# A change to a kernel

A Trainium2 kernel in raw Bass. Each change is traced through the code before it is run; then its result is given, and at the end why.

## The inputs

From the reference program:

~~~python
kernel_name = 'mk_conv_preact_d2_conv_nchw48_2c24cf'
~~~

The reference program's inputs, by name, type and shape:

~~~text
x: float32 [2, 48, 512, 512]
L0_conv_qkv_w: float32 [144, 48, 1, 1]
L0_conv_dw_w: float32 [144, 1, 3, 3]
L0_conv_proj_w: float32 [48, 48, 1, 1]
L0_conv_temperature: float32 [8, 1, 1]
L1_conv_down_w: float32 [48, 48, 5]
L1_conv_down_b: float32 [48]
L1_conv_right_w: float32 [48, 48, 5]
L1_conv_right_b: float32 [48]
L1_conv_left_w: float32 [48, 48, 5]
L1_conv_left_b: float32 [48]
~~~

## The kernel

This version passes the check below. Parts that the changes do not touch are left out, as marked.

~~~python
from contextlib import ExitStack
import concourse.bass as bass
from concourse import mybir
F32 = mybir.dt.float32
F32R = mybir.dt.float32r
ALU = mybir.AluOpType
ACT = mybir.ActivationFunctionType
AX = mybir.AxisListType
B, C, H, W = 2, 48, 512, 512
HEADS = 8
HC = C // HEADS
N = 4
TOK = W // N
# ... lines 14 to 19 stand in the diff
NB = T // N
W2 = W // 2
K = 5
GN_EPS = 1e-5
WAYS = ("down", "up", "right", "left")
# ... lines 25 to 31 left out
def x1_row(t):
    return NP * (t % N // 2) + 2 * (t // N) + t % 2
def program(nc, x, wqkv, dwqkv, projT, temp, down_w, down_b, right_w, right_b, left_w, left_b,
            gstat, gsel, g112, ident, order, out):
    def dram(name, shape):
# ... lines 37 to 45 stand in the diff
            return whole.enter_context(nc.semaphore(name))
# ... lines 47 to 58 stand in the diff
            x1_stats = until_scan("x1_stats", [PP, B, G * NP, 6])
            attT = until_scan("attT", [128, B, NV, 2 * HD])
            eye = until_scan("eye", [TOK, TOK])
# ... lines 62 to 64 left out
            attention(nc, sem, x, wqkv, dwqkv, gstat, gsel, g112, ident, weights, eye, g112_sb, sumsq, ones, gram_sb,
                      v_blocks, scan_high, scan_low, scan_bias, scan_params)
            attention_weights_and_mix(nc, sem, sumsq, ones, gram_sb, temp, eye, order, x, projT, attT, v_blocks, x1_scan, x1_stats, x1_mv)
        scans(nc, sem, scan_high, scan_low, scan_bias, x1_mv, g112_sb, x1_scan, d_rows, u_cols, r_cols, l_rows)
# ... lines 69 to 75 left out
def attention(nc, sem, x, wqkv, dwqkv, gstat, gsel, g112, ident, weights, eye, g112_sb, sumsq, ones, gram_sb,
# ... lines 77 to 81 left out
    EDGE = 64
    CH, FM = 2048, 512
    SLOTS = 4
# ... lines 85 to 93 left out
    with ExitStack() as inner:
            def sbi(name, shape, dt=F32):
                return inner.enter_context(nc.sbuf_tensor(name, shape, dt))
            def psum(name, shape):
                return inner.enter_context(nc.psum_tensor(name, shape, F32))
            tap_high = sbi("tap_high", [128, B, 3, QKV], F32R)
            tap_low = sbi("tap_low", [128, B, 3, QKV], F32R)
# ... lines 101 to 107 stand in the diff
            var, root, scale = sbi("var", [128, 2]), sbi("root", [128, 2]), sbi("scale", [128, 2])
            gstat_sb, gsel_sb = sbi("gstat_sb", [128, 128]), sbi("gsel_sb", [128, 2, 128])
            w1 = sbi("w1", [128, 2, QKV])
            dw, dwe = sbi("dw", [128, 3, QKV]), sbi("dwe", [128, 2, QKV])
            tap_f, edge_f = sbi("tap_f", [128, 3, QKV]), sbi("edge_f", [128, 2, QKV])
# ... lines 113 to 129 left out
            chunk = [sem(f"chunk{s}") for s in range(SLOTS)]
            chunk_used = [sem(f"chunk_used{s}") for s in range(SLOTS)]
# ... lines 132 to 134 left out
            mean_ready, group_mean, mv_ready, group_mv = sem("mean_ready"), sem("group_mean"), sem("mv_ready"), sem("group_mv")
            stat_taken, var_ready, root_ready = sem("stat_taken"), sem("var_ready"), sem("root_ready")
# ... lines 137 to 164 left out
            with nc.Block() as block:
# ... lines 166 to 242 left out
                def _(act):
# ... lines 244 to 276 left out
                    def group(b, g, first=False, last=False):
                        for i in range(NB):
# ... lines 279 to 287 left out
                            if to_b < B:
# ... lines 289 to 293 left out
                                if not (first and i == 0):
                                    act.wait_ge(conv_done[b], N * n)
# ... lines 296 to 313 left out
                    def take_root(b):
                        act.wait_ge(var_ready, b + 1)
                        nc.scalar.activation(root[:], var[:], ACT.Sqrt).then_inc(root_ready, 1)
# ... lines 317 to 328 stand in the diff
                    act.wait_ge(negmean_ready, 1)
                    arrive(0, 0, 0)
                    act.wait_ge(top_filled[0][0], 1)
# ... lines 332 to 441 left out
                def _(v):
                    steps = [0]
                    def link(ins):
                        steps[0] += 1
                        ins.then_inc(dv_step, 1)
                        v.wait_ge(dv_step, steps[0])
# ... lines 448 to 451 left out
                    def small_stats(g, i, half):
# ... lines 453 to 456 left out
                        ins = nc.vector.bn_stats(stats[:, bass.ds(2 * n + half, 1), :], xs1[:, s, half * FM:(half + 1) * FM])
                        if half == 1:
                            ins.then_inc(small_used[s], 1)
                    def own_means():
                        link(nc.vector.bn_aggr(mv[:], stats[:]))
                        nc.vector.tensor_copy(diff[:], mv[:, 0:1]).then_inc(mean_ready, 1)
                    def add_spread(b):
                        v.wait_ge(group_mean, b + 1)
                        ins = nc.vector.tensor_tensor(diff[:], mv[:, 0:1], ps_mean, ALU.subtract)
                        ins.then_inc(stat_taken, 1)
                        v.wait_ge(stat_taken, 2 * b + 1)
                        link(nc.vector.tensor_tensor(diff[:], diff[:], diff[:], ALU.mult))
                        nc.vector.tensor_tensor(mv[:, 1:2], mv[:, 1:2], diff[:], ALU.add).then_inc(mv_ready, 1)
                    def row_stats(b):
                        v.wait_ge(group_mv, b + 1)
                        sel = ps_sel.rearrange("p (l two) -> p l two", two=2)
                        nc.vector.tensor_scalar(var[:], sel[:, :, 1], GN_EPS, None, ALU.add).then_inc(var_ready, 1)
                        nc.vector.tensor_copy(mean0[:, :, b], sel[:, :, 0]).then_inc(stat_taken, 1)
                        v.wait_ge(stat_taken, 2 * b + 2)
                        nc.vector.tensor_scalar(negmean0[:, :, b], mean0[:, :, b], -1.0, None, ALU.mult).then_inc(negmean_ready, 1)
                    def scaled_taps(b):
                        v.wait_ge(var_ready, b + 1)
# ... lines 479 to 481 left out
                        link(nc.vector.tensor_scalar(edge_f[:], dwe[:], scale[:, 1:2], None, ALU.mult))
                        nc.vector.tensor_copy(tap_high[:, b], tap_f[:])
                        link(nc.vector.tensor_copy(edge_high[:, b], edge_f[:]))
                        nc.vector.tensor_tensor(tap_low[:, b], tap_f[:], tap_high[:, b], ALU.subtract)
# ... lines 486 to 493 stand in the diff
                    nc.vector.memset(zero_row[:], 0.0).then_inc(zero_ready, 1)
                    nc.vector.memset(ones[:], 1.0)
                    nc.vector.memset(sumsq[:], 0.0).then_inc(sums_clear, 1)
                    for s in range(SLOTS):
# ... lines 498 to 502 left out
                    for d in range(2):
                        ins = nc.vector.tensor_tensor(dwe[:, d], dwe[:, d], w1[:, 1], ALU.mult)
# ... lines 505 to 509 left out
                    for s in range(SLOTS):
                        v.wait_ge(chunk_used[s], NCH // SLOTS)
# ... lines 512 to 516 left out
                    def fill_top(b, s):
# ... lines 518 to 520 left out
                        for at in (0, W - 2):
                            ins = nc.vector.tensor_copy(raw_edge[:, s, :, at:at + 1].rearrange("p r one -> p (r one)"),
# ... lines 523 to 619 left out
def attention_weights_and_mix(nc, sem, sumsq, ones, gram_sb, temp, eye, order, x, projT, attT, v_blocks, x1_scan, x1_stats, x1_mv):
# ... lines 621 to 624 left out
    with ExitStack() as ctx:
        def sb(name, shape):
            return ctx.enter_context(nc.sbuf_tensor(name, shape, F32))
        def psum(name, shape):
            return ctx.enter_context(nc.psum_tensor(name, shape, F32))
# ... lines 630 to 649 left out
        scaled, spread, negmax, exped = sem("diag_ready"), sem("spread"), sem("negmax"), sem("exped")
# ... lines 651 to 667 left out
        with nc.Block() as block:
# ... lines 669 to 874 left out
            def _(v):
                n = [0]
                def link(ins):
                    n[0] += 1
                    ins.then_inc(step, 1)
                    v.wait_ge(step, n[0])
# ... lines 881 to 908 left out
                def sums(b, g, s, pair):
                    j = G * b + g
                    bank, low, q = 2 * (pair % 2), pair // 2, pair % 2
# ... lines 912 to 917 left out
                def stats(b, g, s, low, last):
                    j = G * b + g
                    v.wait_ge(summed, N * j + 2 * low + 2)
                    for q in range(2):
                        for half in range(2):
                            ins = nc.vector.bn_stats(x1_stats[:, b, bass.ds(NP * g + 4 * low + 2 * q + half, 1), :],
                                                     scan_t[:, s, q, N * half + low:N * half + N:2])
                    if last and low == 1:
                        ins.then_inc(stats_done, 1)
# ... lines 927 to 936 left out
                for b in range(B):
# ... lines 938 to 942 left out
                    for s in range(2):
                        whole(b, G - 2 + s, s, last=s == 1)
# ... lines 945 to 988 stand in the diff
        def convs0(way):
            return (W - 1) * WAYS.index(way)
        def arriving(way, s):
            return lines[IN[way]][:, s if way == "down" else 1 - s]
        def leaving(way, s):
# ... lines 994 to 1020 stand in the diff
                    engine.wait_ge(skipped_in, 16)
            elif k == 0:
                engine.wait_ge(loaded[way][s], landed(way, g, s))
# ... lines 1024 to 1035 stand in the diff
            @block.sync
            def _(sp):
# ... lines 1038 to 1120 stand in the diff
                    store_up(G - 2 + s, s)
                every_store("up")
                load_right(1, 1)
                with sp.Fori(1, G // 2) as i:
# ... lines 1125 to 1135 left out
                        store_left(2 * i + s - 2, s)
                for s in range(2):
                    store_left(G - 2 + s, s)
# ... lines 1139 to 1163 stand in the diff
                            high_products(way, g, k + 1)
# ... lines 1165 to 1176 stand in the diff
                    with pe.Fori(1, G // 2 - 1) as i:
                        steps(way, 2 * i)
                    steps(way, G - 2, last=True)
            @block.vector
            def _(v):
                n = [0]
                def link(ins):
                    n[0] += 1
                    ins.then_inc(gn1_step, 1)
                    v.wait_ge(gn1_step, n[0])
                nc.vector.tensor_copy(mean[:], mv[:, :, 0]).then_inc(mean_ready, 1)
# ... lines 1188 to 1238 stand in the diff
                        steps(way, 2 * i)
                    steps(way, G - 2, last=True)
# ... lines 1241 to 1323 stand in the diff
    with ExitStack() as ctx:
        def sb(name, shape):
            return ctx.enter_context(nc.sbuf_tensor(name, shape, F32))
        xt = sb("fin_x", [FP, 2, 2, 2, NP, W2])
        lt = sb("fin_l", [FP, 2, 2, W // T, NP, T])
        o_t = sb("fin_out", [FP, 2, T, W])
        x_in = [sem(f"fin_x_in{s}") for s in range(2)]
        l_in = [sem(f"fin_l_in{s}") for s in range(2)]
        added = sem("fin_added")
        stored = [sem(f"fin_stored{s}") for s in range(2)]
# ... lines 1334 to 1336 left out
        with nc.Block() as block:
            @block.sync
            def _(sp):
                def load(j, s):
                    sp.dma_start(xt[:, s].rearrange("p q f t w -> p (q f t w)"),
                                 x_runs[bass.ds(j, 1)].rearrange("j p f -> (j p) f")).then_inc(x_in[s], 16)
                    sp.dma_start(lt[:, s].rearrange("p r c h t -> p (r c h t)"),
                                 l_runs[bass.ds(j, 1)].rearrange("j p f -> (j p) f")).then_inc(l_in[s], 16)
# ... lines 1345 to 1351 left out
            def _(act):
# ... lines 1353 to 1359 left out
                for s in range(2):
                    act.wait_ge(stored[s], 16 * (NCH // 2))
            @block.vector
            def _(v):
                def add(j, s, first):
                    v.wait_ge(x_in[s], 8 * (j - s) + 16)
                    v.wait_ge(l_in[s], 8 * (j - s) + 16)
                    if not first:
                        v.wait_ge(stored[s], 8 * (j - s))
                    for r in range(2):
                        for q in range(2):
                            for f in range(2):
                                ins = nc.vector.tensor_tensor(
# ... lines 1373 to 1375 left out
                    ins.then_inc(added, 1)
# ... lines 1377 to 1381 left out
def constants():
    import numpy as np
    parts = 128 // 16
    group = np.arange(128) // parts
    same = (group[:, None] == group[None, :]).astype(np.float32) / np.float32(parts)
    chan = np.arange(C) // GROUP
# ... lines 1388 to 1400 stand in the diff
        turn = 2 * (dx % 2) + dx // 2
        to = 2 * (N * low + turn) + (upper if turn % 2 == 0 else 1 - upper)
        for c in range(HC):
            order[HC * s + c, HC * to + c] = 1.0
# ... lines 1405 to 1420 left out
    for way in ("down", "right", "left"):
# ... lines 1422 to 1431 left out
~~~

## The check

Each version is built for the chip and then run in the instruction-level simulator with its race detector on. The run must end, and the outputs must be finite and agree with the reference within bounds. A version can fail by a data race, a semaphore race, a deadlock, NaN or inf, wrong values, a read of memory that it has not written, or a refusal by the build. The simulator fills memory that was never written with NaN and refuses most reads of bytes that still belong to an earlier tile.

## Change 1, to the kernel above

~~~diff
--- before.py
+++ after.py
@@ -14,6 +14,7 @@
 HD = HC * N * N
 ODD = 64
 PP = ODD + C
+SC = 2 * C
 T = 16
 G = H // T
 NP = T // 2
@@ -37,9 +38,9 @@
         return nc.dram_tensor(name, shape, F32).ap()
     v_blocks = dram("v_blocks", (B, G, 128, NV, NB * TOK))
     x1_scan = dram("x1_scan", (B, C, G * RUN))
-    d_rows = dram("d_rows", (G, PP, T, B, W2))
-    u_cols = dram("u_cols", (G, PP, B, H // 2, T))
-    r_cols = dram("r_cols", (G, PP, T, B, H // 2))
+    d_rows = dram("d_rows", (G, SC, T, B * W2))
+    u_cols = dram("u_cols", (G, 2, C, 2, G, NP * 2 * B * N))
+    r_cols = dram("r_cols", (G, SC, T, B * W2))
     l_rows = dram("l_rows", (B, C, G, 2, W // T, NP, T))
     with ExitStack() as whole:
         def sem(name):
@@ -47,12 +48,12 @@
         def keep(name, shape, dt=F32):
             return whole.enter_context(nc.sbuf_tensor(name, shape, dt))
         weights = ((down_w, down_b), (right_w, right_b), (left_w, left_b))
-        scan_high = keep("scan_high", [PP, len(weights), 3, PP], F32R)
-        scan_low = keep("scan_low", [PP, len(weights), 3, PP], F32R)
-        scan_bias = keep("scan_bias", [PP, len(weights)])
+        scan_high = keep("scan_high", [128, len(weights), 4, SC], F32R)
+        scan_low = keep("scan_low", [128, len(weights), 3, SC], F32R)
+        scan_bias = keep("scan_bias", [SC, len(weights)])
         scan_params = sem("scan_params")
         x1_mv = keep("x1_mv", [PP, B, 2])
-        g112_sb = keep("g112_sb", [PP, PP])
+        g112_sb = keep("g112_sb", [PP, PP + SC])
         with ExitStack() as before_scan:
             def until_scan(name, shape, dt=F32):
                 return before_scan.enter_context(nc.sbuf_tensor(name, shape, dt))
@@ -101,7 +102,7 @@
             edge_high = sbi("edge_high", [128, B, 2, QKV], F32R)
             edge_low = sbi("edge_low", [128, B, 2, QKV], F32R)
             mean0, negmean0 = sbi("mean0", [128, 2, B]), sbi("negmean0", [128, 2, B])
-            scan_taps = sbi("scan_taps", [PP, len(weights), 3, PP])
+            scan_taps = sbi("scan_taps", [SC, len(weights), 3, SC])
             xs = sbi("xs", [128, SLOTS, CH])
             stats = sbi("stats", [128, NCH * PER, 6])
             mv, diff = sbi("mv", [128, 2]), sbi("diff", [128, 1])
@@ -317,12 +318,12 @@
                     act.wait_ge(cleared, 1)
                     for n, (taps, bias) in enumerate(weights):
                         for r in range(2):
-                            act.dma_start(scan_bias[ODD * r:ODD * r + C, n:n + 1], bias).then_inc(scan_params, 16)
+                            act.dma_start(scan_bias[C * r:C * r + C, n:n + 1], bias).then_inc(scan_params, 16)
                             for shift in range(3):
                                 for q in range(2):
                                     k = 2 * (shift - 1) + r - q + K // 2
                                     if 0 <= k < K:
-                                        act.dma_start(scan_taps[ODD * r:ODD * r + C, n, shift, ODD * q:ODD * q + C],
+                                        act.dma_start(scan_taps[C * r:C * r + C, n, shift, C * q:C * q + C],
                                                       taps[k]).then_inc(scan_params, 16)
                     take_root(0)
                     act.wait_ge(tiles_clear, 1)
@@ -486,8 +487,13 @@
                         nc.vector.tensor_tensor(edge_low[:, b], edge_f[:], edge_high[:, b], ALU.subtract).then_inc(taps_ready, 1)
                     def split_scan_taps():
                         v.wait_ge(scan_params, 16 * 3 * (2 * K + 2))
-                        link(nc.vector.tensor_copy(scan_high[:], scan_taps[:]))
-                        nc.vector.tensor_tensor(scan_low[:], scan_taps[:], scan_high[:], ALU.subtract)
+                        rows, spare = slice(0, SC), slice(SC, 128)
+                        nc.vector.tensor_copy(scan_high[rows, :, 3], scan_taps[:, :, 1])
+                        link(nc.vector.tensor_copy(scan_high[rows, :, 0:3], scan_taps[:]))
+                        link(nc.vector.tensor_tensor(scan_low[rows], scan_taps[:], scan_high[rows, :, 0:3], ALU.subtract))
+                        for tile, at, first, shift in ((scan_low, 0, 32, 1), (scan_low, 1, 32, 2), (scan_high, 0, 64, 1),
+                                                       (scan_high, 1, 64, 2), (scan_high, 2, 0, 2), (scan_high, 3, 0, 1)):
+                            nc.vector.tensor_copy(tile[spare, :, at], scan_low[first:first + 32, :, shift])
                     nc.vector.memset(scan_taps[:], 0.0)
                     nc.vector.memset(scan_bias[:], 0.0)
                     nc.vector.memset(dwe[:], 0.0).then_inc(cleared, 1)
@@ -945,44 +951,46 @@
                     v.wait_ge(stats_done, b + 1)
                     nc.vector.bn_aggr(x1_mv[:, b], x1_stats[:, b])
 def scans(nc, sem, w_hi, w_lo, b_sb, mv, g112_sb, x1_scan, d_rows, u_cols, r_cols, l_rows):
-    LP = W2
-    RING = 16
-    LEAD = 4
+    LQ = W2 // 2
+    ROWS, SPARE = slice(0, SC), slice(SC, 128)
+    X, Y = 0, 1
     LAG = 2
-    AHEAD = 2
-    HIS, LOS, SLOTS = 4, 2, 4
+    ACT_AHEAD = 2
+    DVE_AHEAD = 4
+    HIS, LOS, SLOTS = 4, 2, 8
     TAPS_OF = {"down": 0, "up": 0, "right": 1, "left": 2}
+    ACT_SEEDS, DVE_SEEDS = 0, 1
     IN = {"down": 0, "up": 1, "right": 1, "left": 0}
     LOADS = {"down": 4, "up": 2, "right": 1, "left": 1}
-    STORES = {"down": 1, "up": 2, "right": 1, "left": 4}
+    STORES = {"down": 1, "up": 4, "right": 1, "left": 4}
     KEPT = {"down": (0, 0), "up": (1, 1), "right": (1, 0), "left": (1, 1)}
-    FIRST_RIGHT = 1 + 2 * B
+    FIRST_RIGHT = 1 + 2 * 4
     with ExitStack() as ctx:
         def sb(name, shape, dt=F32):
             return ctx.enter_context(nc.sbuf_tensor(name, shape, dt))
-        def psum(name):
-            return ctx.enter_context(nc.psum_tensor(name, [PP, SLOTS, B, LP], F32))
-        lines = [sb(f"lines{n}", [PP, 2, T * B * LP]) for n in range(2)]
-        skipped = sb("skipped", [PP, B, LP])
-        hi = sb("hi", [PP, HIS, B, LP + 2], F32R)
-        lo = sb("lo", [PP, LOS, B, LP + 2], F32R)
-        ring = sb("ring", [PP, RING, B, LP])
-        gn1_scale, gn1_bias = sb("gn1_scale", [PP, B]), sb("gn1_bias", [PP, B])
-        mean, var, root = sb("gn1_mean", [PP, B]), sb("gn1_var", [PP, B]), sb("gn1_root", [PP, B])
-        off, gm = sb("gn1_off", [PP, B]), sb("gn1_gm", [PP, B])
-        down_shift = sb("down_shift", [PP, B])
-        ps, gn_ps = psum("scan_ps"), ctx.enter_context(nc.psum_tensor("gn1_ps", [PP, 2, B], F32))
-        edges_clear, between_clear = sem("edges_clear"), sem("between_clear")
+        lines = [sb(f"lines{n}", [SC, 2, T * B * W2]) for n in range(2)]
+        skipped = sb("skipped", [SC, B * W2])
+        hi = sb("hi", [128, HIS, 2, B, LQ + 2], F32R)
+        lo = sb("lo", [128, LOS, 2, B, LQ + 2], F32R)
+        gn1_scale, gn1_bias = sb("gn1_scale", [SC, B]), sb("gn1_bias", [SC, B])
+        mean, spread = sb("gn1_mean", [PP, B]), sb("gn1_spread", [PP, B])
+        off, gm = sb("gn1_off", [PP, B]), sb("gn1_gm", [SC, B])
+        var, root = sb("gn1_var", [SC, B]), sb("gn1_root", [SC, B])
+        down_shift = sb("down_shift", [SC, B])
+        banks = ctx.enter_context(nc.psum_tensor("scan_ps", [PP, SLOTS, 2, B, LQ], F32))
+        ps = banks[ROWS]
+        gn_ps = banks[:, 0, 0, 0, 0:3 * B].rearrange("p (a b) -> p a b", b=B)
+        edges_clear = sem("edges_clear")
         mean_ready, group_mean, var_ready, group_var = (
             sem("gn1_mean_ready"), sem("gn1_group_mean"), sem("gn1_var_ready"), sem("gn1_group_var"))
         sum_ready, root_ready, scale_ready, gn1_step = (
             sem("gn1_sum_ready"), sem("gn1_root_ready"), sem("gn1_scale_ready"), sem("gn1_step"))
         slots_set, conv_done, low_done = sem("slots_set"), sem("conv_done"), sem("low_done")
-        hi_ready, state_done, lo_ready = sem("hi_ready"), sem("state_done"), sem("lo_ready")
-        seeded = {way: sem(f"{way}_seeded") for way in WAYS}
+        hi_ready, state_done, lo_ready, pool_spare = sem("hi_ready"), sem("state_done"), sem("lo_ready"), sem("pool_spare")
+        act_seeded = {way: sem(f"{way}_act_seeded") for way in WAYS}
+        dve_seeded = {way: sem(f"{way}_dve_seeded") for way in WAYS}
         loaded = {way: [sem(f"{way}_loaded{s}") for s in range(2)] for way in WAYS}
         stored = {way: [sem(f"{way}_stored{s}") for s in range(2)] for way in WAYS}
-        laid = {way: sem(f"{way}_laid") for way in ("up", "left")}
         skipped_in, first_right = sem("skipped_in"), sem("first_right")
         def states0(way):
             return W * WAYS.index(way)
@@ -994,27 +1002,30 @@
             return lines[1 - IN[way]][:, s]
         def landed(way, g, s):
             return 8 * LOADS[way] * (g - s) + 16 * LOADS[way] * (1 - KEPT[way][s])
-        def line(way, s, k, kept=False):
+        def line(way, s, k, b, kept=False):
             if way == "down":
-                return arriving(way, s).rearrange("p (b t n) -> p b t n", b=B, t=T)[:, :, x1_row(k)]
+                row = arriving(way, s).rearrange("p (b t n) -> p b t n", b=B, t=T)[:, b, x1_row(k)]
+                return row.rearrange("p (m x) -> p x m", x=2)
             if way == "right":
-                return arriving(way, s).rearrange("p (b n t) -> p b n t", b=B, t=T)[:, :, :, k]
-            at = T - 1 - k
+                q, x, m = k % 2, k // 2 % 2, k // 4
+                tile = arriving(way, s).rearrange("p (q u j y x b m) -> p q y b (u j) x m", q=2, u=G, j=4, y=2, x=2, b=B)
+                return tile[:, q, :, b, :, x, m]
+            rows, at = arriving(way, s), T - 1 - k
             if kept and way == "up":
                 back = T * s + k
                 if back == 2 * T - 1:
-                    return skipped[:]
+                    return skipped[:].rearrange("p (x b m) -> p x b m", x=2, b=B)[:, :, b]
                 if back:
-                    s, at = (back + 1) // T, T - 1 - (back + 1) % T
-            return arriving(way, s).rearrange("p (t b n) -> p t b n", b=B, t=T)[:, at]
-        def state(way, s, k):
-            if way in laid:
-                return ring[:, RING - 1 - k % RING]
-            return leaving(way, s).rearrange("p (t b n) -> p t b n", b=B, t=T)[:, k % T]
+                    rows, at = arriving(way, (back + 1) // T), T - 1 - (back + 1) % T
+            return rows.rearrange("p (t x b m) -> p t x b m", t=T, x=2, b=B)[:, at, :, b]
         def high_of(k):
-            return hi[:, k % HIS, :, 1:LP + 1]
+            return hi[ROWS, k % HIS, :, :, 1:LQ + 1]
         def low_of(k):
-            return lo[:, k % LOS, :, 1:LP + 1]
+            return lo[ROWS, k % LOS, :, :, 1:LQ + 1]
+        def spare_of(tile, x):
+            return tile[SPARE, x, :, 1:LQ + 1]
+        def odd_rows(k, at):
+            return hi[at:at + 128 - SC, k % HIS, Y, :, 1:LQ + 1]
         def arrived(engine, way, g, s, k, kept):
             if kept and KEPT[way][s]:
                 if way == "up" and s == 1 and k == T - 1:
@@ -1024,12 +1035,15 @@
         def slot_free(engine, way, g, k, kept):
             if not (way == "down" and kept and k < SLOTS):
                 engine.wait_ge(lo_ready, states0(way) + T * g + k - SLOTS + 1)
+        def await_seeds(engine, way, n):
+            engine.wait_ge(act_seeded[way], n)
+            engine.wait_ge(dve_seeded[way], n)
         def high_free(engine, way, g, k, first):
             if not (way == "down" and first and k < HIS):
                 engine.wait_ge(state_done, states0(way) + T * g + k - HIS + 1)
         def load_down(queue, g, s, q):
             for b in range(B):
-                queue.dma_start(arriving("down", s)[ODD * q:ODD * q + C].rearrange("p (b x) -> p b x", b=B)[:, b],
+                queue.dma_start(arriving("down", s)[C * q:C * q + C].rearrange("p (b x) -> p b x", b=B)[:, b],
                                 x1_groups(x1_scan, b)[:, bass.ds(g, 1), q].rearrange("c g f t n -> c (g f t n)")
                                 ).then_inc(loaded["down"][s], 16)
         with nc.Block() as block:
@@ -1038,83 +1052,81 @@
                 def one(t, g):
                     return t[bass.ds(g, 1)]
                 def load_up(g, s, last=False):
-                    rows = arriving("up", s).rearrange("p (t x) -> p t x", t=T)
-                    here = one(d_rows, g * -1 + (G - 1)).rearrange("g p t b n -> (g p) t (b n)")
-                    before = one(d_rows, G - 1 if last else g * -1 + (G - 2)).rearrange("g p t b n -> (g p) t (b n)")
+                    rows = arriving("up", s).rearrange("p (t n) -> p t n", t=T)
+                    here = one(d_rows, g * -1 + (G - 1)).rearrange("g p t n -> (g p) t n")
+                    before = one(d_rows, G - 1 if last else g * -1 + (G - 2)).rearrange("g p t n -> (g p) t n")
                     sp.dma_start(rows[:, 1:T], here[:, 0:T - 1]).then_inc(loaded["up"][s], 16)
                     sp.dma_start(rows[:, 0:1], before[:, T - 1:T]).then_inc(loaded["up"][s], 16)
                 def load_right(g, s):
-                    sp.dma_start(arriving("right", s), one(u_cols, g).rearrange("g p b h t -> (g p) (b h t)")
+                    sp.dma_start(arriving("right", s), one(u_cols, g).rearrange("g r c q u n -> (g r c) (q u n)")
                                  ).then_inc(loaded["right"][s], 16)
                 def load_left(g, s):
-                    sp.dma_start(arriving("left", s), one(r_cols, g * -1 + (G - 1)).rearrange("g p t b n -> (g p) (t b n)")
+                    sp.dma_start(arriving("left", s), one(r_cols, g * -1 + (G - 1)).rearrange("g p t n -> (g p) (t n)")
                                  ).then_inc(loaded["left"][s], 16)
                 def consumed(way, g):
-                    sp.wait_ge(seeded[way], T * g - T)
+                    sp.wait_ge(hi_ready, states0(way) + T * g - T)
+                def written(way, g):
+                    sp.wait_ge(state_done, states0(way) + T * g + T)
                 def store_rows(way, dst, g, s):
-                    sp.wait_ge(state_done, states0(way) + T * g + T)
-                    sp.dma_start(one(dst, g).rearrange("g p a b c -> (g p) (a b c)"), leaving(way, s)).then_inc(stored[way][s], 16)
-                def all_laid(way, g):
-                    sp.wait_ge(laid[way], (T // LEAD) * g + T // LEAD)
+                    written(way, g)
+                    sp.dma_start(one(dst, g).rearrange("g p t n -> (g p) (t n)"), leaving(way, s)).then_inc(stored[way][s], 16)
                 def store_up(g, s):
-                    for b in range(B):
-                        tile = leaving("up", s).rearrange("p (b c x) -> p b c x", b=B, c=W // T)[:, b]
-                        sp.dma_start(u_cols[:, :, b, bass.ds(g * -NP + NP * (G - 1), NP)].rearrange("c p h t -> p c (h t)"),
-                                     tile).then_inc(stored["up"][s], 16)
+                    for q in range(2):
+                        tile = leaving("up", s)[C * q:C * q + C].rearrange("p (r c n) -> p r c n", r=2, c=W // T)
+                        for r in range(2):
+                            sp.dma_start(u_cols[:, r, :, q, bass.ds(g * -1 + (G - 1), 1)].rearrange("g c u n -> c g (u n)"),
+                                         tile[:, r]).then_inc(stored["up"][s], 16)
                 def store_left(g, s):
-                    all_laid("left", g)
+                    written("left", g)
                     for b in range(B):
                         for r in range(2):
-                            tile = leaving("left", s)[ODD * r:ODD * r + C].rearrange("p (b g x) -> p b g x", b=B, g=G)[:, b]
+                            tile = leaving("left", s)[C * r:C * r + C].rearrange("p (b g x) -> p b g x", b=B, g=G)[:, b]
                             sp.dma_start(l_rows[b, :, :, r, bass.ds(g * -1 + (G - 1), 1)].rearrange("c g w h t -> c g (w h t)"),
                                          tile).then_inc(stored["left"][s], 16)
                 def every_store(way):
                     for s in range(2):
                         sp.wait_ge(stored[way][s], 16 * STORES[way] * (G // 2))
                 def first_columns():
-                    return arriving("right", 0).rearrange("p (b h t) -> p b h t", b=B, t=T)
+                    return arriving("right", 0).rearrange("p (q u n) -> p q u n", q=2, u=G)
                 def hand_on(s):
-                    all_laid("up", G - 2 + s)
-                    rest = leaving("up", s).rearrange("p (b c h t) -> p b c h t", b=B, c=W // T, t=T)
-                    for b in range(B):
-                        sp.dma_start(first_columns()[:, b, NP * (1 - s):NP * (2 - s)].rearrange("p h t -> p (h t)"),
-                                     rest[:, b, 0].rearrange("p h t -> p (h t)")).then_inc(first_right, 16)
-                for s in range(2):
-                    sp.wait_ge(between_clear, s + 1)
+                    written("up", G - 2 + s)
+                    for q in range(2):
+                        rest = leaving("up", s)[C * q:C * q + C].rearrange("p (r c n) -> p r c n", r=2, c=W // T)
+                        for r in range(2):
+                            sp.dma_start(first_columns()[C * r:C * r + C, q, 1 - s], rest[:, r, 0]).then_inc(first_right, 16)
+                for s in range(2):
                     load_down(sp, s, s, 0)
                 with sp.Fori(1, G // 2) as i:
                     for s in range(2):
                         consumed("down", 2 * i + s)
-                        for q in range(2):
-                            load_down(sp, 2 * i + s, s, q)
+                        load_down(sp, 2 * i + s, s, 0)
                         store_rows("down", d_rows, 2 * i + s - 2, s)
                 for s in range(2):
                     store_rows("down", d_rows, G - 2 + s, s)
                 for s in range(2):
                     sp.wait_ge(stored["down"][s], 16 * (G // 2 - 1))
-                sp.dma_start(skipped[:].rearrange("p b n -> p (b n)"),
-                             one(d_rows, G - 3)[:, :, T - 1].rearrange("g p b n -> (g p) (b n)")).then_inc(skipped_in, 16)
+                sp.dma_start(skipped[:], one(d_rows, G - 3)[:, :, T - 1].rearrange("g p n -> (g p) n")).then_inc(skipped_in, 16)
                 every_store("down")
                 for s in range(2):
                     consumed("up", 2 + s)
                     load_up(2 + s, s)
-                    all_laid("up", s)
+                    written("up", s)
                     store_up(s, s)
                 with sp.Fori(2, G // 2 - 1) as i:
                     for s in range(2):
                         consumed("up", 2 * i + s)
                         load_up(2 * i + s, s)
-                        all_laid("up", 2 * i + s - 2)
+                        written("up", 2 * i + s - 2)
                         store_up(2 * i + s - 2, s)
                 for s in range(2):
                     consumed("up", G - 2 + s)
                     load_up(G - 2 + s, s, last=s == 1)
-                    all_laid("up", G - 4 + s)
+                    written("up", G - 4 + s)
                     store_up(G - 4 + s, s)
-                sp.wait_ge(seeded["up"], T * (G - 1))
+                consumed("up", G)
                 for s in range(2):
                     sp.wait_ge(stored["up"][s], 16 * STORES["up"] * (G // 2 - 1))
-                sp.dma_start(first_columns()[:, :, 2 * NP:], one(u_cols, 0)[:, :, :, 2 * NP:].rearrange("g p b h t -> (g p) b h t")
+                sp.dma_start(first_columns()[:, :, 2:], one(u_cols, 0)[:, :, :, :, 2:].rearrange("g r c q u n -> (g r c) q u n")
                              ).then_inc(first_right, 16)
                 for s in range(2):
                     hand_on(s)
@@ -1139,25 +1151,34 @@
                 every_store("left")
             @block.tensor
             def _(pe):
-                def slot(k):
-                    return ps[:, k % SLOTS]
+                def half(way, k, x, taps, at, of, x_in, shift, rows=ROWS):
+                    return nc.tensor.matmul(ps[:, k % SLOTS, x], taps[rows, TAPS_OF[way], at], of[rows, x_in, :, shift:shift + LQ],
+                                            start=False, stop=False, skip_group_check=True)
                 def high_products(way, g, k):
-                    pe.wait_ge(seeded[way], T * g + k + 1)
+                    high = hi[:, (k - 1) % HIS]
+                    await_seeds(pe, way, T * g + k + 1)
                     pe.wait_ge(hi_ready, states0(way) + T * g + k)
-                    for shift in range(3):
-                        last = nc.tensor.matmul(slot(k), w_hi[:, TAPS_OF[way], shift], hi[:, (k - 1) % HIS, :, shift:shift + LP],
-                                                start=False, stop=False, skip_group_check=True)
-                    last.then_inc(conv_done, 1)
+                    nc.tensor.matmul(ps[:, k % SLOTS], w_hi[ROWS, TAPS_OF[way], 1], high[ROWS, :, :, 1:LQ + 1],
+                                     start=False, stop=False, skip_group_check=True)
+                    half(way, k, X, w_hi, 0, high, Y, 0)
+                    half(way, k, Y, w_hi, 0, high, X, 1)
+                    half(way, k, X, w_hi, 2, high, Y, 1)
+                    half(way, k, Y, w_hi, 2, high, X, 2).then_inc(conv_done, 1)
                 def low_products(way, g, k):
+                    high, low, every = hi[:, (k - 1) % HIS], lo[:, (k - 1) % LOS], slice(0, 128)
                     pe.wait_ge(hi_ready, states0(way) + T * g + k + 1)
-                    for shift in range(3):
-                        nc.tensor.matmul(slot(k), w_lo[:, TAPS_OF[way], shift], hi[:, (k - 1) % HIS, :, shift:shift + LP],
-                                         start=False, stop=False, skip_group_check=True)
+                    half(way, k, Y, w_lo, 0, high, X, 1, every)
+                    half(way, k, X, w_lo, 0, high, Y, 0)
+                    half(way, k, X, w_lo, 1, high, X, 1, every)
+                    half(way, k, Y, w_lo, 2, high, X, 2)
+                    pe.wait_ge(pool_spare, states0(way) + T * g + k)
                     pe.wait_ge(lo_ready, states0(way) + T * g + k)
-                    for shift in range(3):
-                        last = nc.tensor.matmul(slot(k), w_hi[:, TAPS_OF[way], shift], lo[:, (k - 1) % LOS, :, shift:shift + LP],
-                                                start=False, stop=shift == 2, skip_group_check=True)
-                    last.then_inc(low_done, 1)
+                    half(way, k, Y, w_hi, 0, low, X, 1, every)
+                    half(way, k, X, w_hi, 0, low, Y, 0)
+                    half(way, k, X, w_hi, 1, low, X, 1, every)
+                    half(way, k, Y, w_hi, 3, low, Y, 1, every)
+                    half(way, k, X, w_hi, 2, low, Y, 1, every)
+                    half(way, k, Y, w_hi, 2, low, X, 2).then_inc(low_done, 1)
                 def steps(way, g, first=False, last=False):
                     for k in range(2 * T):
                         if not (last and k == 2 * T - 1):
@@ -1165,12 +1186,14 @@
                         if not (first and k == 0):
                             low_products(way, g, k)
                 pe.wait_ge(mean_ready, 1)
-                nc.tensor.matmul(gn_ps[:, 0, 0:B], g112_sb[:], mean[:], start=True, stop=True).then_inc(group_mean, 1)
+                nc.tensor.matmul(gn_ps[:, 0], g112_sb[:, 0:PP], mean[:], start=True, stop=True)
+                nc.tensor.matmul(gn_ps[ROWS, 1], g112_sb[:, PP:PP + SC], mean[:], start=True, stop=True).then_inc(group_mean, 1)
                 pe.wait_ge(var_ready, 1)
-                nc.tensor.matmul(gn_ps[:, 1, 0:B], g112_sb[:], var[:], start=True, stop=True).then_inc(group_var, 1)
+                nc.tensor.matmul(gn_ps[ROWS, 2], g112_sb[:, PP:PP + SC], spread[:], start=True, stop=True).then_inc(group_var, 1)
                 pe.wait_ge(edges_clear, 1)
+                pe.wait_ge(sum_ready, 1)
                 for j in range(SLOTS):
-                    nc.tensor.matmul(slot(j), w_hi[:, 0, 0], hi[:, 0, :, 0:LP], start=True, stop=False, skip_group_check=True
+                    nc.tensor.matmul(ps[:, j], w_hi[ROWS, 0, 0], hi[ROWS, 0, :, :, 0:LQ], start=True, stop=False, skip_group_check=True
                                      ).then_inc(slots_set, 1)
                 for way in WAYS:
                     steps(way, 0, first=True)
@@ -1188,51 +1211,52 @@
                 nc.vector.memset(hi[:].bitcast(F32), 0.0)
                 nc.vector.memset(lo[:].bitcast(F32), 0.0).then_inc(edges_clear, 1)
                 v.wait_ge(group_mean, 1)
-                link(nc.vector.tensor_copy(gm[:], gn_ps[:, 0, 0:B]))
-                link(nc.vector.tensor_tensor(off[:], mean[:], gm[:], ALU.subtract))
+                link(nc.vector.tensor_copy(gm[:], gn_ps[ROWS, 1]))
+                link(nc.vector.tensor_tensor(off[:], mean[:], gn_ps[:, 0], ALU.subtract))
                 link(nc.vector.tensor_tensor(off[:], off[:], off[:], ALU.mult))
-                nc.vector.tensor_tensor(var[:], mv[:, :, 1], off[:], ALU.add).then_inc(var_ready, 1)
+                nc.vector.tensor_tensor(spread[:], mv[:, :, 1], off[:], ALU.add).then_inc(var_ready, 1)
                 v.wait_ge(group_var, 1)
-                nc.vector.tensor_scalar(var[:], gn_ps[:, 1, 0:B], GN_EPS, None, ALU.add).then_inc(sum_ready, 1)
+                nc.vector.tensor_scalar(var[:], gn_ps[ROWS, 2], GN_EPS, None, ALU.add).then_inc(sum_ready, 1)
                 v.wait_ge(root_ready, 1)
                 inverse_root(nc, link, gn1_scale[:], var[:], root[:])
                 link(nc.vector.scalar_tensor_tensor(gn1_bias[:], gm[:], -1.0, gn1_scale[:], ALU.mult, ALU.mult))
                 nc.vector.tensor_scalar(down_shift[:], gn1_bias[:], b_sb[:, 0:1], None, ALU.add).then_inc(scale_ready, 1)
+                v.wait_ge(scale_ready, 1)
                 def seed(way, g, s, k, kept=False, bare=False):
                     arrived(v, way, g, s, k % T, kept)
                     slot_free(v, way, g - s, k, kept)
-                    to, of = ps[:, k % SLOTS], line(way, s, k % T, kept)
+                    b = DVE_SEEDS
+                    to, of = ps[:, k % SLOTS, :, b], line(way, s, k % T, b, kept)
                     if way == "down":
                         shift = gn1_bias if bare else down_shift
-                        for b in range(B):
-                            ins = nc.vector.tensor_scalar(to[:, b], of[:, b], gn1_scale[:, b:b + 1], shift[:, b:b + 1], ALU.mult, ALU.add)
+                        ins = nc.vector.tensor_scalar(to, of, gn1_scale[:, b:b + 1], shift[:, b:b + 1], ALU.mult, ALU.add)
                     elif bare:
                         ins = nc.vector.tensor_copy(to, of)
                     else:
                         ins = nc.vector.tensor_scalar(to, of, b_sb[:, TAPS_OF[way]:TAPS_OF[way] + 1], None, ALU.add)
-                    ins.then_inc(seeded[way], 1)
+                    ins.then_inc(dve_seeded[way], 1)
                 def steps(way, g, first=False, last=False):
                     for k in range(2 * T):
                         done = states0(way) + T * g + k
                         v.wait_ge(hi_ready, done + 1)
+                        nc.vector.tensor_copy(spare_of(lo[:, k % LOS], Y), odd_rows(k, 0))
                         if not (first and k == 0):
                             v.wait_ge(low_done, convs0(way) + T * g + k)
                         if not (way == "down" and first and k < LOS):
                             v.wait_ge(state_done, done - LOS + 1)
                         nc.vector.tensor_tensor(low_of(k), ps[:, k % SLOTS], high_of(k), ALU.subtract).then_inc(lo_ready, 1)
-                        ahead = k + AHEAD
+                        ahead = k + DVE_AHEAD
                         if ahead < 2 * T:
                             seed(way, g + ahead // T, ahead // T, ahead, first)
                         elif not last:
                             seed(way, g + ahead // T, ahead // T - 2, ahead - 2 * T)
                 v.wait_ge(slots_set, SLOTS)
-                v.wait_ge(scale_ready, 1)
                 for way in WAYS:
-                    if way in laid:
+                    if way == "right":
+                        v.wait_ge(first_right, 16 * FIRST_RIGHT)
+                    elif way in ("up", "left"):
                         v.wait_ge(state_done, states0(way))
-                    elif way == "right":
-                        v.wait_ge(first_right, 16 * FIRST_RIGHT)
-                    for k in range(AHEAD):
+                    for k in range(DVE_AHEAD):
                         seed(way, 0, 0, k, True, k == 0)
                     steps(way, 0, first=True)
                     with v.Fori(1, G // 2 - 1) as i:
@@ -1241,83 +1265,95 @@
             @block.gpsimd
             def _(pool):
                 def room(way, g, s, k, kept):
-                    if way in laid:
-                        if k % LEAD == 0 and not (kept and T * s + k < RING):
-                            pool.wait_ge(laid[way], (T // LEAD) * g + k // LEAD - (RING // LEAD - 1))
-                    elif k == 0:
+                    if k == 0:
                         if not kept:
                             pool.wait_ge(stored[way][s], 8 * STORES[way] * (g - s))
                         elif way == "right":
                             pool.wait_ge(stored["up"][s], 16 * STORES["up"] * (G // 2))
-                def steps(way, g, kept=False):
+                def state(way, s, k):
+                    high, low = high_of(k), low_of(k)
+                    if way == "up":
+                        r, h = (T - 1 - k % T) % 2, (T - 1 - k % T) // 2
+                        tile = leaving(way, s).rearrange("p (r c h x b m) -> p r h (x b) c m", r=2, c=W // T, h=NP, x=2, b=B)
+                        return (tile[:, r, h], high.rearrange("p x b (c m) -> p (x b) c m", c=W // T),
+                                low.rearrange("p x b (c m) -> p (x b) c m", c=W // T))
+                    if way == "left":
+                        tile = leaving(way, s).rearrange("p (b m x t) -> p x b m t", b=B, x=2, t=T)
+                        return tile[..., T - 1 - k % T], high, low
+                    return leaving(way, s).rearrange("p (t x b m) -> p t x b m", t=T, x=2, b=B)[:, k % T], high, low
+                def spare(k):
+                    nc.gpsimd.tensor_copy(spare_of(lo[:, k % LOS], X), odd_rows(k, 64)).then_inc(pool_spare, 1)
+                def steps(way, g, first=False, last=False):
                     for k in range(2 * T):
-                        s = k // T
-                        room(way, g + s, s, k % T, kept)
-                        pool.wait_ge(hi_ready, states0(way) + T * g + k + 1)
+                        s, has_next = k // T, not (last and k == 2 * T - 1)
+                        room(way, g + s, s, k % T, first)
+                        pool.wait_ge(hi_ready, states0(way) + T * g + k + 1 + has_next)
                         pool.wait_ge(lo_ready, states0(way) + T * g + k + 1)
-                        nc.gpsimd.tensor_tensor(state(way, s, k), high_of(k), low_of(k), ALU.add).then_inc(state_done, 1)
-                for s in range(2):
-                    nc.gpsimd.memset(arriving("down", s)[32:64], 0.0).then_inc(between_clear, 1)
-                pool.wait_ge(between_clear, 2)
+                        to, high, low = state(way, s, k)
+                        nc.gpsimd.tensor_tensor(to, high, low, ALU.add).then_inc(state_done, 1)
+                        if has_next:
+                            spare(k + 1)
                 for way in WAYS:
-                    steps(way, 0, True)
-                    with pool.Fori(1, G // 2) as i:
+                    pool.wait_ge(hi_ready, states0(way) + 1)
+                    spare(0)
+                    steps(way, 0, first=True)
+                    with pool.Fori(1, G // 2 - 1) as i:
                         steps(way, 2 * i)
+                    steps(way, G - 2, last=True)
             @block.scalar
             def _(act):
-                def lay(way, s, k, j):
-                    b, m = (j // 4, j % 4) if way == "up" else (j // 2, j % 2)
-                    at = RING - LEAD - k % RING
-                    if way == "left":
-                        to = leaving(way, s).rearrange("p (b n t) -> p b n t", b=B, t=T)[:, b, :, T - LEAD - k + 2 * m:T - LEAD - k + 2 * m + 2]
-                        return nc.scalar.copy(to, ring[:, at + 2 * m:at + 2 * m + 2, b].rearrange("p t n -> p n t"))
-                    r, q = m // 2, m % 2
-                    h = (T - LEAD - k) // 2
-                    tile = leaving(way, s).rearrange("p (b c h m q) -> p b h c m q", b=B, c=W // T, h=NP, q=2)
-                    rows = ring[ODD * q:ODD * q + C, at + r:at + LEAD:2, b]
-                    return nc.scalar.copy(tile[ODD * r:ODD * r + C, b, h:h + LEAD // 2, :, :, q],
-                                          rows.rearrange("p t (c m) -> p t c m", c=W // T))
-                def lay_block(way, g, s, k, at, of):
-                    n_ops = 8 if way == "up" else 4
-                    if at == 0 and k == 0 and not (isinstance(g, int) and g < 2):
-                        act.wait_ge(stored[way][s], 8 * STORES[way] * (g - s))
-                    if at == 0:
-                        act.wait_ge(state_done, states0(way) + T * g + k + LEAD)
-                    for j in range((n_ops * at + of - 1) // of, (n_ops * (at + 1) + of - 1) // of):
-                        ins = lay(way, s, k, j)
-                        if j == n_ops - 1:
-                            ins.then_inc(laid[way], 1)
-                def behind(way, g, k):
-                    at = k - LAG - LEAD - (k - LAG) % LEAD
-                    gone, s = (g + at // T, at // T) if at >= 0 else (g - 1, 1)
-                    for half in range(2):
-                        lay_block(way, gone, s, at % T, 2 * ((k - LAG) % LEAD) + half, 2 * LEAD)
+                def seed(way, g, s, k, kept=False, bare=False):
+                    arrived(act, way, g, s, k % T, kept)
+                    act.wait_ge(dve_seeded[way], T * (g - s) + k + 1)
+                    b = ACT_SEEDS
+                    to, of = ps[:, k % SLOTS, :, b], line(way, s, k % T, b, kept)
+                    if way == "down":
+                        shift = gn1_bias if bare else down_shift
+                        ins = nc.scalar.activation(to, of, ACT.Identity, bias=shift[:, b:b + 1], scale=gn1_scale[:, b:b + 1])
+                    elif bare:
+                        ins = nc.scalar.copy(to, of)
+                    else:
+                        ins = nc.scalar.activation(to, of, ACT.Identity, bias=b_sb[:, TAPS_OF[way]:TAPS_OF[way] + 1], scale=1.0)
+                    ins.then_inc(act_seeded[way], 1)
                 def steps(way, g, first=False, last=False):
                     for k in range(2 * T):
                         if first and k == 0:
-                            act.wait_ge(seeded[way], 1)
+                            await_seeds(act, way, 1)
                         else:
                             act.wait_ge(conv_done, convs0(way) + T * g + k)
                         high_free(act, way, g, k, first)
                         nc.scalar.copy(high_of(k), ps[:, k % SLOTS]).then_inc(hi_ready, 1)
-                        if way in laid:
-                            if not (first and k < LEAD + LAG):
-                                behind(way, g, k)
-                for s in range(2):
-                    act.wait_ge(between_clear, s + 1)
+                        if way == "down" and k == LAG and not first:
+                            await_seeds(act, way, T * g)
+                            load_down(act, g + 1, 1, 1)
+                        if way == "down" and k == T + LAG and not last:
+                            await_seeds(act, way, T * g + T)
+                            load_down(act, g + 2, 0, 1)
+                        ahead = k + ACT_AHEAD
+                        if ahead < 2 * T:
+                            seed(way, g + ahead // T, ahead // T, ahead, first)
+                        elif not last:
+                            seed(way, g + ahead // T, ahead // T - 2, ahead - 2 * T)
+                        act.wait_ge(hi_ready, states0(way) + T * g + k + 1)
+                        nc.scalar.copy(spare_of(hi[:, k % HIS], X), odd_rows(k, 32))
+                for s in range(2):
                     load_down(act, s, s, 1)
                 act.wait_ge(sum_ready, 1)
                 nc.scalar.activation(root[:], var[:], ACT.Sqrt).then_inc(root_ready, 1)
                 act.wait_ge(edges_clear, 1)
                 act.wait_ge(scale_ready, 1)
+                act.wait_ge(slots_set, SLOTS)
                 for way in WAYS:
+                    if way == "right":
+                        act.wait_ge(first_right, 16 * FIRST_RIGHT)
+                    elif way in ("up", "left"):
+                        act.wait_ge(state_done, states0(way))
+                    for k in range(ACT_AHEAD):
+                        seed(way, 0, 0, k, True, k == 0)
                     steps(way, 0, first=True)
                     with act.Fori(1, G // 2 - 1) as i:
                         steps(way, 2 * i)
                     steps(way, G - 2, last=True)
-                    if way in laid:
-                        for k in range(2 * T, 2 * T + LEAD + LAG):
-                            behind(way, G - 2, k)
 def final_sum(nc, sem, x1_scan, l_rows, out):
     FP = 128
     NCH = B * C * G // FP
@@ -1388,13 +1424,14 @@
     gsel = np.zeros((128, 2, 128), np.float32)
     taps = np.concatenate([np.arange(32)] * 3 + [np.arange(32, C)] * 2)
     edge = np.concatenate([np.arange(32, C)] * 8)
-    g112 = np.zeros((PP, PP), np.float32)
+    g112 = np.zeros((PP, PP + SC), np.float32)
     for lay, of in enumerate((taps, edge)):
         gsel[:, lay] = (group[:, None] == chan[None, of]) / np.float32(parts)
     own = (chan[:C, None] == chan[None, :C]).astype(np.float32) / np.float32(GROUP)
     for r in range(2):
         for q in range(2):
             g112[ODD * r:ODD * r + C, ODD * q:ODD * q + C] = own / 2
+            g112[ODD * r:ODD * r + C, PP + C * q:PP + C * q + C] = own / 2
     order = np.zeros((HD, HD), np.float32)
     for s in range(N * N):
         upper, low, dx = s // N // 2, s // N % 2, s % N
~~~

### Trace

1. Hunks in order.
- `SC = 96`.
- `d_rows`, `u_cols`, `r_cols` are reshaped to 96 rows.
- `scan_high` becomes [128,3,4,96], `scan_low` [128,3,3,96], `g112_sb` [112,208].
- `scan_taps` and the bias and tap DMAs start at `C*r`.
- `split_scan_taps` fills spare rows 96:128.
- `scans`: 8 PSUM slots, `gn_ps` inside bank 0, `ring`/`laid`/`between_clear` removed, `pool_spare`, `act_seeded`, `dve_seeded` added.
- `line`, `spare_of`, `odd_rows`, `await_seeds` are new or rewritten.
- SP: `consumed` on `hi_ready`, `written` on `state_done`, 4 up stores.
- PE: 5 high and 10 low matmuls.
- DVE seeds b=1, ACT seeds b=0, Pool writes states directly; each copies one spare quadrant.
- `g112` gains 96 columns.

2. Space. A slot is 2·2·128 fp32 = 2 KiB, so 8 slots take all 8 banks and no other PSUM tensor is allocated in `scans`. `ring` (32 KiB) leaves SBUF. The kept tiles grow by 576 − 576 + 384 = 384 bytes. The DRAM declaration and load of `g112` are left out.

3. Bank 0 shared with `gn_ps`. DVE reads after `group_mean`. PE's third matmul waits `var_ready`, which follows the linked reads. Could the slot-setting matmul overwrite the variance early? `pe.wait_ge(sum_ready, 1)` prevents it. Those `start=True` matmuls write all 512 columns on partitions 0:96. By the Trainium skill, "PSUM — Partial Sum Buffer", that sets the written-bits and engine seeds leave them alone, so later matmuls add onto the seeds.

4. Tap algebra. Half-position n = 2m+x, pad offset 1. Output X needs (tap0,Y,0), (tap1,X,1), (tap2,Y,1); output Y needs (tap0,X,1), (tap1,Y,1), (tap2,X,2). `high_products` issues all six. In w_hi×low, index 3 is the copy of tap 1, and six appear. In w_lo×high four appear directly; (X,tap2,Y) and (Y,tap1,Y) come from spares:
- hi spare X = Y rows 32:64, paired with `scan_low` 0 (shift 1, output Y) and 1 (shift 2, output X).
- lo spare X = rows 64:96, paired with `scan_high` 0 (shift 1, Y) and 1 (shift 2, X).
- lo spare Y = rows 0:32, paired with `scan_high` 3 (shift 1, Y) and 2 (shift 2, X).
Each quadrant is covered once per output. The unwritten spare of `scan_low` index 2 is never read, since `w_lo, 2` uses `ROWS`.

5. Slot lifetime for state k. DVE seeds after `lo_ready ≥ k−7`, the read of state k−8. ACT seeds after `dve_seeded ≥ k+1`. PE waits both seeds, ACT copies after `conv_done`, PE low waits `hi_ready ≥ k+1`, DVE reads after `low_done`. One engine touches the bank at a time.

6. Spare copies.
- DVE writes lo[k%2] spare Y before its `low_done` wait. Is the old content still being read? Its reader is low(k−1), and step k−1 waited `low_done ≥ k−1`. PE reads the new content after `lo_ready`, raised by the next DVE instruction; the PSUM page gives VectorE a strict FIFO queue.
- Pool `spare(k+1)` follows `hi_ready ≥ k+2` and `lo_ready ≥ k+1`; the latter implies low(k), the last reader of that slot. Count per way is 1+511 = 512 = W, matching `states0`. low(1) needs 1, low(511) needs 511.
- ACT's copy waits its own `hi_ready ≥ k+1`; low(k+1) waits `hi_ready ≥ k+2`, raised later on ACT.
- Overwriting hi[k%4]: `state_done ≥ k−3` covers the Pool and DVE readers of state k−4. `conv_done ≥ k` covers low(k−3), because high(k) is issued after low(k−2) and the Trainium skill, "TensorE: Matmul & The Clock Gate", says matmuls finish in program order.

7. Cycle? ACT step k needs DVE seed k+2, issued in DVE step k−2, which needs low(k−2), which needs hi(k−2), `spare(k−3)` and lo(k−3). Pool state k needs hi(k+1), which needs state k−3. On the last trip `has_next` is false and the wait is 512. All dependencies point backwards.

8. Down loads. `landed` = 32(g−s)+64: group 2 needs 128, i.e. 4 first DMAs, 2 from SP, 2 from ACT. ACT at g=0, k=18 waits 16 seeds and loads group 2; DVE needs it at k=28. At g=2, k=2 ACT waits 32 seeds and loads group 3; at g=30 it loads group 31 and skips 32. SP waits `hi_ready ≥ 16(g−1)`, which lies behind both seeds of group g−2, so new increments follow the earlier waits. With rows 0:48 and 48:96 loaded, no gap remains for the removed memset.

9. Direct state writes. Up writes `lines[0]`, last read by down seeds that precede `hi_ready > 512`. `room` for g=2 waits 8·4·2 = 64, the four stores of group 0. Right writes `lines[0]` after `stored["up"] ≥ 1024`. The `hand_on` reads of it are covered because both seeders wait `first_right ≥ 144`, which is 1+2·4 DMAs. `first_columns` is `lines[1][:,1]`, freed by `consumed("up", G)` = 496 states. Each final up store follows the `hand_on` call of its own `s`, which waits `written`. The left loop of SP is partly left out.

10. Layouts. Up tile (r c h x b m) = 2·32·8·2·2·4 = 8192. Column = 16c+4m+2x+q, row in group = 2h+r = 15−k. The store puts it at `u_cols[c, r, :, q, 31−g]`. Right reads q = k%2, x = k//2%2, m = k//4, the inverse. With h = 2j+y the half-row is 2(4u+j)+y, so (u j) is the 128-long index, strides 128 and 32 merging. `hand_on(s)` holds group 30+s, u = 1−s. Left (b m x t) equals the old (b n t). Down, `skipped` and right share (x b m).

11. Legality. Pool touches only SBUF. DVE two-input operands start at partition 0 with at most one PSUM input. Access patterns have three free dims at most. Pool's copy reads partitions 64:96 and writes 96:128 in F32R. The GPSIMD page ties each core to 16 partitions for ordinary compute; on a builder refusing a quadrant-shifted copy the Trainium skill does not say. This stays open, as do the added register expressions in ACT's loop and the `tile[..., i]` indexing.

12. Weighing. No certain fault follows from the printed lines: counts, orderings, written-before-read and index maps agree. The remaining risk is a build refusal from step 11. The riskiest new access is the Pool write of lo's spare rows against PE reads, closed by `pool.wait_ge(lo_ready, ... + k + 1)` before it and `pe.wait_ge(pool_spare, ...)` after it. The forecast is a pass.

Verdict before the run: it passes the check (chance of passing: 72 in 100).

### Result

The version failed with a data race.

~~~text
RaceCondition: Serialization hazard (Pool instruction with Q7 core 0 reading SBUF partitions 64-79 then Pool instruction with Q7 core 4 reading SBUF partitions 64-79): the earlier instruction is Pool instruction #238 and engine Pool is only synchronized with Pool instructions through #237 when the current instruction issues; two Q7 cores both reading, or both writing, the same 16 SBUF partitions at the same time can corrupt data and hang the Pool engine (seen on trn2 hardware). Make the Pool engine wait for the earlier instruction's completion before it issues the current one.
Earlier instruction:
I-19427 :  PL TensorCopy wait:S[hi_ready]>=1 out=[dt.float32r@lo_set+99841:[[1040, 32], [130, 2], [1, 128]]] in=[dt.float32r@hi_set+133381:[[2080, 32], [130, 2], [1, 128]]]  update:S[pool_spare]++1
Current instruction:
I-19430 :  PL TensorTensor wait:S[lo_ready]>=1 out=[dt.float32@lines1_set:[[16384, 96], [1, 512]]] in=[dt.float32r@hi_set+1:[[2080, 96], [130, 4], [1, 128]], dt.float32r@lo_set+1:[[1040, 96], [130, 4], [1, 128]]] op=AluOpType.add  update:S[state_done]++1
~~~

## Trying a fix

The earlier instruction, Pool #238, is `spare(0)`: its input is `odd_rows(0, 64)`, so core 0, counted from start partition 64, reads partitions 64-79. The current one is the first `tensor_tensor` of `steps("down", 0, first=True)`: its operands start at partition 0, so core 4 reads 64-79. Between them Pool waits only on `hi_ready` and `lo_ready`; nothing awaits `pool_spare`, and Pool is synchronized through #237 only. The added `spare` line set this off. The opposite order has the same slip: `spare(k + 1)` follows the add without a wait on `state_done`, as does `spare(0)` of the next way. A repair needs a completion wait on each side. Both counters exist already, and waits around the add also cover the loop edges and changes of way.

~~~diff
--- before.py
+++ after.py
@@ -1291,5 +1291,7 @@
                         pool.wait_ge(lo_ready, states0(way) + T * g + k + 1)
                         to, high, low = state(way, s, k)
+                        pool.wait_ge(pool_spare, states0(way) + T * g + k + 1)
                         nc.gpsimd.tensor_tensor(to, high, low, ALU.add).then_inc(state_done, 1)
+                        pool.wait_ge(state_done, states0(way) + T * g + k + 1)
                         if has_next:
                             spare(k + 1)
~~~

Before the add of state k exactly `states0(way) + T * g + k + 1` spare copies have been issued, and after it as many adds, so both waits are reachable and count Pool's own completed work. Every shifted copy and every add are then apart, across ways too. The waits point backwards only and close no cycle. The remaining risk is a second fault behind this early stop, in the new layouts, the loads or a left-out line. Chance of passing: 77 in 100.

The patched version passed the check.

The run confirms that the two waits on Pool's own counters end the reported race, and the simulator reported no further fault; the patched version was not run on a chip. They cure the fault and give up the overlap of copy and add. The first try wrongly counts "as does `spare(0)` of the next way": its `hi_ready` wait already follows the last `state_done`. Neither wait was tested alone.

## Why change 1 failed

By the message, two Q7 cores must not read, or write, the same 16 partitions at once; the cores are counted from the operand's start partition. Before the change Pool's loop held only adds that started at partition 0, and the shifted `memset` of `[32:64]` was closed by `pool.wait_ge(between_clear, 2)`. By the message, a trn2 chip can corrupt data and hang here.

The trace in hindsight. Step 11 reached the instruction and asked the wrong question: "Pool's copy reads partitions 64:96 and writes 96:128". It treated the shift as a matter of legality and never looked at the copy's neighbours on Pool. The mapping that it took from the GPSIMD page, core k on partitions 16k to 16k+15, does not hold for a compute operand that starts elsewhere than at partition 0.

Step 6 ("Pool `spare(k+1)` follows `hi_ready ≥ k+2` and `lo_ready ≥ k+1`") and step 12 closed the copy against other engines only. Neither asked what orders it against the add before it and the add after it on Pool. The GPSIMD page's statement that consecutive Pool instructions are no barrier between cores should have prompted that question for a shifted copy.

The feared build refusal did not occur: the patched version keeps the shifted copy and passes. Step 12 is false where it says that the orderings agree and that no certain fault follows from the printed lines: the unordered copy and add are both printed.

To carry over. When a change adds a Pool instruction whose operands start on another partition than those of its neighbours, list the Pool instructions before and after it in which another core reads the same 16 partitions that it reads or writes the same 16 that it writes, and those that share bytes with it that either writes, on whatever core, and look on Pool itself for an explicit drain between the two or a wait for the earlier one's completion; a wait by another engine orders them only if Pool in turn waits on something that follows it.
